# A change to a kernel

A Trainium2 kernel in raw Bass. Each change is traced through the code before it is run; then its result is given, and at the end why.

## The inputs

From the reference program:

~~~python
kernel_name = 'mk_seq_postln_d1_jaxref_r8_73e5c8'
~~~

The reference program's inputs, by name, type and shape:

~~~text
L0_attn_x: float32 [2, 1024, 256]
L0_attn_w_dkv: float32 [256, 64]
L0_attn_w_kr: float32 [256, 64]
L0_attn_w_uk: float32 [64, 2048]
L0_attn_w_uv: float32 [64, 2048]
L0_attn_w_dq: float32 [256, 192]
L0_attn_w_qr: float32 [192, 1024]
L0_attn_w_uq: float32 [192, 2048]
L0_attn_w_o: float32 [2048, 256]
L0_ffn_w1: float32 [682, 256]
L0_ffn_w3: float32 [682, 256]
L0_ffn_w2: float32 [256, 682]
~~~

## The kernel

This version passes the check below. Parts that the changes do not touch are left out, as marked.

~~~python
import math
from contextlib import ExitStack
import numpy as np
import concourse.bass as bass
from concourse import mybir
B, S, D = 2, 1024, 256
H, DR, DN, DV = 16, 64, 128, 128
KVR, QR = 64, 192
HID = 682
THETA = 10000.0
EPS = 1e-5
P = 128
QT = S // P
KT = S // P
KC = D // P
PAIRS = H // 2
HALF = S // 2
GROUPS = 4
HT = -(-HID // P)
# ... lines 20 to 23 left out
TILES = 4 * 4
EXP0, PT0, LO0, PV0, OUT0, ROW0, Y0, STORED0, READ0 = 2, 4, 2, 1, 1, 1, 2, 1, 1
# ... lines 26 to 31 left out
def build(nc, x, w_dkv, w_kr, w_uk, w_uv, w_dq, w_qr, w_uq, w_o, w1, w3, w2, cos, sin, out):
    F = mybir.dt.float32
    R = mybir.dt.float32r
    F16 = mybir.dt.float16
    I32 = mybir.dt.int32
    ALU = mybir.AluOpType
    ACT = mybir.ActivationFunctionType
    AX = mybir.AxisListType
    SCALE = 1.0 / math.sqrt(DR + DN)
    x_v = x.rearrange("b (t p) d -> b p t d", p=P)
# ... lines 42 to 47 stand in the diff
            return ctx.enter_context(nc.semaphore(name))
        def sb(stack, name, shape, dt):
            return stack.enter_context(nc.sbuf_tensor(name, shape, dt))
        base = -(-nc.sbuf_base // 64) * 64
        arena = sb(ctx, "arena", [P, (nc.sbuf_usable_end - base) // 4 - 32], F)
        top = [0]
        def lay(start, *tensors):
            made, at = [], start
            for name, shape, dt in tensors:
                made.append(nc.alloc_sbuf_tensor_at(name, shape, dt, offset=base + at))
# ... lines 58 to 69 stand in the diff
            ("minus_half", [P, 4], F),
            ("nmax", [P, 4], F), ("den", [P, 2, 2, 4], F), ("rden", [P, 2, 2, 4], F),
# ... lines 72 to 83 stand in the diff
        (PT_hi, PT_lo), _ = lay(SHARED_AT, ("PT_hi", [P, 2, 2, KT, HALF], F16), ("PT_lo", [P, 2, 2, KT, HALF], F16))
        (xq, xT, tcos, tsin, wkr, wkv, wdq, wdq_b), WORK_AT = lay(
            SHARED_AT, ("xq", [P, QT, D], F), ("xT", [P, KC, S], F), ("tcos", [P, S], F), ("tsin", [P, S], F),
            ("wkr", [P, KC, DR], F), ("wkv", [P, KC, P], F), ("wdq", [P, KC, P], F),
            ("wdq_b", [P, KC, 2, QR - P], F))
        (cq_hi, cq_lo, cq_s), MUL_AT = lay(
            WORK_AT, ("cq_hi", [P, S], R), ("cq_lo", [P, S], R),
            ("cq_s", [P, S], R))
# ... lines 92 to 105 stand in the diff
        (ones, asum), AT = lay(AT, ("ones", [P, P], F), ("asum", [P, 4], F))
        assert AT <= HEAD_AT
        (tern,), AT = lay(HEAD_AT, ("tern", [P, W], R))
        (below,), AT = lay(AT, ("below", [P, HT * D], F))
        assert AT <= SHARED_AT
        (w13, w2n, wT, AT_sb), _ = lay(
            WORK_AT, ("w13", [P, 2, HT, D], F), ("w2n", [P, KC, HT * P], F), ("wT", [P, 2, QR + 2 * KVR], F),
            ("AT", [P, 2, 2, P], F))
        ff = (w13[:, 0, :, :].rearrange("p t d -> p (t d)"), w13[:, 1, :, :].rearrange("p t d -> p (t d)"),
              w2n[:, :, :].rearrange("p t h -> p (t h)"))
        assert top[0] <= 4 * arena.shape[1], (top[0], 4 * arena.shape[1])
        Sa = ctx.enter_context(nc.psum_tensor("Sa", [P, S], F))
        Sb = ctx.enter_context(nc.psum_tensor("Sb", [P, S], F))
        Ta = ctx.enter_context(nc.psum_tensor("Ta", [P, HALF], F))
        Tb = ctx.enter_context(nc.psum_tensor("Tb", [P, HALF], F))
        Oa = ctx.enter_context(nc.psum_tensor("Oa", [P, HALF], F))
        Ob = ctx.enter_context(nc.psum_tensor("Ob", [P, HALF], F))
        SS, TS, OS = (Sa, Sb), (Ta, Tb), (Oa, Ob)
        SQ = (Sa[:, 0:HALF], Sa[:, HALF:S], Sb[:, 0:HALF], Sb[:, HALF:S])
        Y_BANKS = (SQ[2], SQ[3], SQ[2], SQ[3], SQ[2], SQ[3], Ta[:, :], Tb[:, :])
        FF = (SQ[2], SQ[3], Ta[:, :], Tb[:, :])
        held = sem("held")
        const_ready = sem("const_ready")
        w_qk_in = (sem("w_qk_in0"), sem("w_qk_in1"))
        w_o_in = (sem("w_o_in0"), sem("w_o_in1"), sem("w_o_in2"))
# ... lines 131 to 137 stand in the diff
        ff_tern, ff_ps, ff_sb, ff_out = sem("ff_tern"), sem("ff_ps"), sem("ff_sb"), sem("ff_out")
        proj_in = sem("proj_in")
        w_small = sem("w_small")
        xT_ps, xT_sb = sem("xT_ps"), sem("xT_sb")
        kv_ps, cqa_ps, cqb_ps = sem("kv_ps"), sem("cqa_ps"), sem("cqb_ps")
        k_lat, k_step, k_hi = sem("k_lat"), sem("k_step"), sem("k_hi")
        v_ps, v_hi = sem("v_ps"), sem("v_hi")
        cq_hid, cq_lod = sem("cq_hid"), sem("cq_lod")
        q_ps, rope_mul, rope_sum, lat_out = sem("q_ps"), sem("rope_mul"), sem("rope_sum"), sem("lat_out")
        turned_out = (sem("even_out"), sem("odd_out"))
        q_split_hi, q_split_lo = sem("q_split_hi"), sem("q_split_lo")
        scores_ready, max_ready, exp_done = sem("scores_ready"), sem("max_ready"), sem("exp_done")
# ... lines 150 to 156 stand in the diff
        h_ps, silu_done, gate_done = sem("h_ps"), sem("silu_done"), sem("gate_done")
        ghi_done, glo_done, y_ps, y_res = sem("ghi_done"), sem("glo_done"), sem("y_ps"), sem("y_res")
        y_ready, y_out, y_stored = sem("y_ready"), sem("y_out"), sem("y_stored")
        y_read = sem("y_read")
        block = ctx.enter_context(nc.Block())
        def hold(eng, s, value):
            eng.wait_ge(s, value)
            eng.sem_inc(held, 1)
        @block.sync
        def _(sp):
            def absorbed_weights(part, heads):
                cols = slice(heads[0] * DN, heads[1] * DN)
                sp.dma_start(wuq_a[:, cols], w_uq[0:P, cols]).then_inc(w_qk_in[part], 16)
                sp.dma_start(wuq_b[:, cols], w_uq[P:QR, cols]).then_inc(w_qk_in[part], 16)
                sp.dma_start(wuk[:, cols], w_uk[:, cols]).then_inc(w_qk_in[part], 16)
                sp.dma_start(wuv[:, cols], w_uv[:, cols]).then_inc(w_qk_in[part], 16)
            def output_weights(part, heads):
                sp.dma_start(wo[:, heads[0]:heads[1], :], wo_v[:, heads[0]:heads[1], :]).then_inc(w_o_in[part], 16)
# ... lines 175 to 179 left out
            sp.wait_ge(pad_ready, 3)
            for i, w in enumerate((w1, w3)):
                sp.dma_start(w13[:, i, 0:HT - 1, :],
                             w[0:(HT - 1) * P, :].rearrange("(t p) d -> p t d", p=P)).then_inc(w_ff_in, 16)
                sp.dma_start(w13[0:LAST, i, HT - 1, :], w[(HT - 1) * P:HID, :]).then_inc(w_ff_in, 16)
            sp.dma_start(w2n[:, :, 0:HID], w2.rearrange("(t p) h -> p t h", p=P)).then_inc(w_ff_in, 16)
            sp.dma_start(wqr[:, 0, :], w_qr[0:P, :]).then_inc(w_qr_in, 16)
            sp.dma_start(wqr[0:64, 1, :], w_qr[P:QR, :]).then_inc(w_qr_in, 16)
            sp.dma_start(wqr[64:128, 1, :], w_qr[P:QR, :]).then_inc(w_qr_in, 16)
            with sp.Fori(0, B) as b:
                sp.wait_ge(pv_done, b * 2 * PAIRS + PV0)
                sp.dma_start(xq[:, :, :], x_v[b]).then_inc(proj_in, 16)
                for kc in range(KC):
                    rows = slice(kc * P, (kc + 1) * P)
                    sp.dma_start(wkr[:, kc, :], w_kr[rows, :]).then_inc(proj_in, 16)
                    sp.dma_start(wkv[:, kc, DR:P], w_dkv[rows, :]).then_inc(proj_in, 16)
                    sp.dma_start(wdq[:, kc, :], w_dq[rows, 0:P]).then_inc(proj_in, 16)
                    for a in range(2):
                        sp.dma_start(wdq_b[:, kc, a, :], w_dq[rows, P:QR]).then_inc(proj_in, 16)
# ... lines 199 to 206 stand in the diff
                        sp.wait_ge(rope_sum, b * 2 * GROUPS + 2 * g + j + 1)
# ... lines 208 to 216 stand in the diff
        @block.gpsimd
        def _(pool):
            nc.gpsimd.memset(ident[:, :], 0.0).then_inc(const_ready, 1)
            nc.gpsimd.memset(ones[:, :], 1.0).then_inc(const_ready, 1)
            nc.gpsimd.memset(minus_half[:, :], -0.5).then_inc(const_ready, 1)
            pool.wait_ge(const_ready, 3)
            nc.gpsimd.affine_select(out=ident[:, :], in_=ident[:, :], compare_op=ALU.not_equal, fill=1.0, base=0,
                                    pattern=[[-1, P]], channel_multiplier=1).then_inc(const_ready, 1)
            for i in range(2):
                nc.gpsimd.memset(w13[:, i, HT - 1, :], 0.0).then_inc(pad_ready, 1)
            nc.gpsimd.memset(w2n[:, :, HID:HT * P], 0.0).then_inc(pad_ready, 1)
            pool.sem_inc(y_stored, STORED0)
            with pool.Fori(0, B) as b:
                def split_low(tile, pair, a):
                    pool.wait_ge(q_split_hi, pair * 2 + a + 1)
                    nc.gpsimd.tensor_tensor(Q_lo[:, a, :], QO[:, tile, :], Q_hi[:, a, :].bitcast(F),
                                            ALU.subtract).then_inc(q_split_lo, 1)
                for g in range(GROUPS):
                    for j, op in enumerate((ALU.subtract, ALU.add)):
# ... lines 236 to 238 left out
                        nc.gpsimd.tensor_tensor(turned[:, j, :], qmul[:, 2 * j, :], qmul[:, 2 * j + 1, :],
                                                op).then_inc(rope_sum, 1)
                    if g == 1:
                        for a in range(2):
                            split_low(a, b * PAIRS, a)
                def widen(group, h):
                    hold(pool, rden_ready, group + 1)
# ... lines 246 to 256 stand in the diff
                pair_pool(0, True, False)
                with pool.Fori(1, PAIRS - 1) as p:
                    pair_pool(p, False, False)
                pair_pool(PAIRS - 1, False, True)
                widen(b * PAIRS * 2 + 2 * PAIRS - 1, 1)
                def power(h, n):
                    pool.wait_ge(ln_step, n)
# ... lines 264 to 269 stand in the diff
                    nc.gpsimd.tensor_tensor(g_lo[:, t, :], gate[:, t % 2, :], g_hi[:, t, :].bitcast(F),
# ... lines 271 to 277 stand in the diff
                low_part(1, 1)
                power(0, b * 4 + 3)
                for t in range(2, HT):
                    low_part(1, t)
                    if t == 3:
                        store(0)
                power(1, b * 4 + 4)
                store(1)
                pool.wait_ge(y_out, b * 32 + 32)
                pool.sem_inc(y_stored, 1)
        @block.scalar
        def _(act_):
            def copy(o, i, scale=1.0):
                return nc.scalar.activation(o, i, ACT.Copy, scale=scale)
            act_.sem_inc(exp_done, EXP0)
            act_.sem_inc(row_ready, ROW0)
            def weights_out(h):
                act_.wait_ge(wt_ps, h + 1)
                if h >= 2:
                    act_.wait_ge(prod_ps, h - 1)
                copy(wT[:, h % 2, :], TS[h % 2][:, 0:QR + 2 * KVR]).then_inc(wt_sb, 1)
            def products_out(j):
                act_.wait_ge(prod_ps, 2 * j + 2)
                if j >= 2:
                    act_.wait_ge(back_ps, j - 1)
                bank = OS[j % 2]
                copy(AT_sb[:, j % 2, 0, :], bank[:, 0:P])
                copy(AT_sb[:, j % 2, 1, :].rearrange("p (c r) -> p c r", c=2),
                     bank[:, P:QR].unsqueeze(1).broadcast_to([P, 2, QR - P])).then_inc(at_sb, 1)
            def product_high(j):
                act_.wait_ge(back_ps, j + 1)
                tile = 4 * (j // 2) + 2 + j % 2
                copy(Wq_hi[:, tile, :, :], SQ[j % 2][:, 0:256].rearrange("p (c m) -> p c m", c=2)).then_inc(prod_hi, 1)
# ... lines 311 to 316 left out
            def rotary_high(j, c):
                act_.wait_ge(w_qr_in, 48)
                src = wqr[:, c, :].rearrange("p (g m two) -> p two g m", two=2, m=P)[:, j]
                copy(Wq_hi[:, j::4, c, :], src).then_inc(qr_hi, 1)
            weights_out(0)
            weights_out(1)
            for h in range(H):
# ... lines 324 to 327 left out
                if h in (9, 10):
                    absolute_sum(h - 8)
                if h >= 12:
                    rotary_high((h - 12) // 2, h % 2)
                if h + 2 < H:
                    weights_out(h + 2)
            product_high(PAIRS - 1)
# ... lines 335 to 340 stand in the diff
                act_.wait_ge(proj_in, b * 208 + 208)
                copy(wkv[:, :, 0:DR].rearrange("p c (two i) -> p c two i", two=2),
                     wkr[:, :, :].rearrange("p c (i two) -> p c two i", two=2)).then_inc(w_small, 1)
                for n in range(4):
                    act_.wait_ge(xT_ps, b * 4 + n + 1)
                    copy(xT[:, n % 2, n // 2 * HALF:(n // 2 + 1) * HALF], (Oa[:, :], Ob[:, :], SQ[0], SQ[1])[n]).then_inc(xT_sb, 1)
# ... lines 347 to 358 stand in the diff
                def split_high(tile, pair, a, free):
                    if free is not None:
# ... lines 361 to 368 stand in the diff
                        act_.wait_ge(q_ps, b * 4 * GROUPS + 4 * g + 3 + i)
                        for n in range(2):
                            for a in range(2):
                                bank = (TS, OS)[i][n]
                                copy(QO[64:128, 4 * g + 2 * i + a, n * HALF:(n + 1) * HALF],
                                     bank[64 * a:64 * a + 64, :]).then_inc(lat_out, 1)
                    if g == 1:
# ... lines 376 to 379 left out
                        for a in range(2):
                            split_high(a, b * PAIRS, a, None)
                def exponent(tile, n):
                    act_.wait_ge(max_ready, tile + 1)
                    act_.wait_ge(pt_ps, tile * 2 + 2)
                    nc.scalar.activation(probs[:, n % 2, :], SS[n % 2][:, :], ACT.Exp, bias=nmax[:, n % 4:n % 4 + 1],
                                         accum_out=den[:, n // 8 % 2, n // 4 % 2, n % 4:n % 4 + 1]).then_inc(exp_done, 1)
# ... lines 387 to 391 left out
                def row_out(group):
                    act_.wait_ge(row_ps, group + 1)
                    act_.wait_ge(out_ready, group + 1)
                    copy(rden_row[:, :], Ob[:, :]).then_inc(row_ready, 1)
                def pair_act(p, first, last):
                    pair = b * PAIRS + p
# ... lines 398 to 420 left out
                def silu(h, t):
# ... lines 422 to 426 left out
                    nc.scalar.activation(act[:, t % 2, :], bank, ACT.Silu, scale=ffs[:, 0:1]).then_inc(silu_done, 1)
                def gate_high(h, t):
                    act_.wait_ge(gate_done, b * 2 * HT + HT * h + t + 1)
                    if h == 1 and t == 0:
                        act_.wait_ge(y_ps, b * 8 + 4)
                    copy(g_hi[:, t, :], gate[:, t % 2, :]).then_inc(ghi_done, 1)
# ... lines 433 to 442 left out
                for t in range(2, HT):
                    silu(1, t)
                    gate_high(1, t)
        @block.vector
        def _(dve):
            dve.sem_inc(pt_lo, LO0)
            dve.sem_inc(out_ready, OUT0)
            dve.sem_inc(y_ready, Y0)
# ... lines 451 to 461 stand in the diff
                dve.wait_ge(ff_step, 1)
                nc.vector.tensor_scalar(ffs[:, 3:6], ffs[:, 0:3], 0.5, None, ALU.mult).then_inc(ff_step, 1)
                nc.vector.tensor_tensor(ffs[:, 6:7], ffs[:, 1:2], ffs[:, 2:3], ALU.mult).then_inc(ff_step, 1)
                dve.wait_ge(ff_step, 3)
            def ternary_weight(i):
                if i:
                    dve.wait_ge(ff_tern, i)
                nc.vector.tensor_scalar(below[:, :], ff[i], -1.0, ffs[:, 3 + i:4 + i], ALU.mult, ALU.is_gt).then_inc(ff_step, 1)
                dve.wait_ge(ff_step, 4 + i)
                nc.vector.scalar_tensor_tensor(ff[i], ff[i], ffs[:, 3 + i:4 + i], below[:, :], ALU.is_gt,
                                               ALU.subtract).then_inc(ff_tern, 1)
            for j in range(PAIRS):
                product_low(j)
                if j == 3:
                    dve.wait_ge(w_ff_in, 80)
                    dve.wait_ge(pad_ready, 3)
                    nc.vector.tensor_reduce(asum[:, 0:1], ff[0], AX.X, ALU.add,
# ... lines 479 to 482 left out
                    ternary_weight(j - 5)
            for j in range(2):
                for c in range(2):
                    dve.wait_ge(qr_hi, 2 * j + c + 1)
                    src = wqr[:, c, :].rearrange("p (g m two) -> p two g m", two=2, m=P)[:, j]
                    nc.vector.tensor_tensor(Wq_lo[:, j::4, c, :], src, Wq_hi[:, j::4, c, :].bitcast(F),
# ... lines 489 to 494 stand in the diff
                nc.vector.tensor_tensor(kmul[0:32, 1, :], Sa[32:64, :], tsin[32:64, :], ALU.mult).then_inc(k_step, 1)
                dve.wait_ge(k_step, K0 + 2)
                nc.vector.tensor_tensor(Kf[0:32, :], kmul[0:32, 0, :], kmul[0:32, 1, :], ALU.subtract).then_inc(k_step, 1)
                nc.vector.tensor_tensor(Kf[32:64, :], kmul[32:64, 0, :], kmul[32:64, 1, :], ALU.add).then_inc(k_step, 1)
                dve.wait_ge(cq_hid, b * 3 + 1)
                nc.vector.scalar_tensor_tensor(cq_lo[:, :], Sb[:, :], SCALE, cq_hi[:, :].bitcast(F), ALU.mult,
                                               ALU.subtract).then_inc(cq_lod, 1)
                dve.wait_ge(cq_hid, b * 3 + 3)
                for n in range(2):
                    low = cq_s[64:128, n * HALF:(n + 1) * HALF]
                    nc.vector.scalar_tensor_tensor(low, TS[n][64:128, :], SCALE, low.bitcast(F), ALU.mult,
                                                   ALU.subtract).then_inc(cq_lod, 1)
# ... lines 507 to 510 left out
                nc.vector.tensor_scalar(vscale[64:128, 1:2], vscale[64:128, 0:1], 1e-30, None, ALU.max).then_inc(k_step, 1)
# ... lines 512 to 515 left out
                nc.vector.reciprocal(vscale[64:128, 2:3], vscale[64:128, 0:1]).then_inc(k_step, 1)
                nc.vector.tensor_scalar(vscale[64:128, 3:4], vscale[64:128, 0:1], 1.0 / (PROB_UP * VAL_UP), None,
                                        ALU.mult).then_inc(k_step, 1)
                dve.wait_ge(k_step, K0 + 9)
                nc.vector.tensor_copy(vscale[0:64, 3:4], vscale[64:128, 3:4])
                nc.vector.tensor_scalar(kmul[64:128, 0, :], Kf[64:128, :], vscale[64:128, 2:3], VAL_UP, ALU.mult,
                                        ALU.mult).then_inc(k_step, 1)
                dve.wait_ge(k_hi, b + 1)
                nc.vector.tensor_tensor(K_lo[:, :], Kf[:, :], K_hi[:, :].bitcast(F), ALU.subtract).then_inc(k_step, 1)
                dve.wait_ge(v_hi, b + 1)
                nc.vector.tensor_tensor(V_lo[:, :, :], Oa[:, :].rearrange("p (k c) -> p k c", k=KT), V_hi[:, :, :],
                                        ALU.subtract).then_inc(cq_lod, 1)
                dve.wait_ge(k_step, K0 + 11)
                for g in range(GROUPS):
                    for j, (tile, table, dst) in enumerate(((0, tcos, 0), (0, tsin, 2), (1, tsin, 1), (1, tcos, 3))):
# ... lines 531 to 534 left out
                        nc.vector.tensor_tensor(qmul[:, dst, :], SS[tile][:, :], table[:, :], ALU.mult).then_inc(rope_mul, 1)
                def maximum(tile, n):
                    dve.wait_ge(scores_ready, tile + 1)
                    nc.vector.tensor_reduce(nmax[:, n % 4:n % 4 + 1], SS[n % 2][:, :], AX.X, ALU.max,
                                            negate=True).then_inc(max_ready, 1)
                def transposed_low(tile, n):
                    for j in range(2):
                        dve.wait_ge(pt_hi, tile * 2 + j + 1)
                        place = (slice(None), 1 - n // 8, n // 4 % 2, slice(4 * j, 4 * j + 4), slice(n % 4 * P, n % 4 * P + P))
                        nc.vector.scalar_tensor_tensor(PT_lo[place], TS[j][:, :].rearrange("p (k q) -> p k q", k=4),
                                                       PROB_UP, PT_hi[place], ALU.mult, ALU.subtract).then_inc(pt_lo, 1)
                def reciprocal(group, h):
                    dve.wait_ge(exp_done, EXP0 + group * 8 + 8)
                    nc.vector.reciprocal(rden[:, h], den[:, h]).then_inc(rden_ready, 1)
# ... lines 549 to 555 stand in the diff
                    t0 = pair * TILES
                    for n in range(TILES):
                        h = n // 8
                        if n % 8 == 0:
                            if not first:
                                normalise(pair * 2 + h - 2, p * 2 - 2, h)
                            if not (first and h == 0):
                                reciprocal(pair * 2 + h - 1, 1 - h)
                        if not (last and n >= TILES - 2):
                            maximum(t0 + n + 2, n + 2)
                        transposed_low(t0 + n, n)
                for n in range(2):
                    maximum(b * PAIRS * TILES + n, n)
# ... lines 569 to 572 left out
                pair_dve(PAIRS - 1, False, True)
                group = b * PAIRS * 2 + 2 * PAIRS
                normalise(group - 2, 2 * PAIRS - 2, 0)
                reciprocal(group - 1, 1)
                def statistics(t, n):
                    nc.vector.bn_stats(stats[:, t, :], tok(res, t)).then_inc(att_res, 1)
                    hold(dve, att_res, n + 2)
                    nc.vector.bn_aggr(mv[:, t, :], stats[:, t, :]).then_inc(att_res, 1)
                def add_eps(h, n):
                    dve.wait_ge(att_res, n)
                    nc.vector.tensor_scalar(ve[:, 4 * h:4 * h + 4], mv[:, 4 * h:4 * h + 4, 1], EPS, None,
                                            ALU.add).then_inc(ln_step, 1)
                A0 = b * 48
# ... lines 586 to 592 stand in the diff
                def first_norm(h):
                    dve.wait_ge(ln_pow, b * 4 + h + 1)
# ... lines 595 to 601 stand in the diff
                def x1_low(h):
                    for c in range(KC):
                        dve.wait_ge(x1T_hid, b * 4 + 2 * h + c + 1)
                        nc.vector.tensor_tensor(x1T_lo[h][:, c, :], TS[c][:, :], x1T_hi[h][:, c, :].bitcast(F),
                                                ALU.subtract).then_inc(x1T_lod, 1)
                def gate_tile(h, t):
                    u = b * 2 * HT + HT * h + t
                    dve.wait_ge(silu_done, u + 1)
                    if HT * h + t >= 2:
                        dve.wait_ge(glo_done, u - 1)
                    bank = (Ob[:, :], Sa[:, HALF:S])[t % 2]
                    nc.vector.tensor_tensor(gate[:, t % 2, :], bank, act[:, t % 2, :], ALU.mult).then_inc(gate_done, 1)
                def result_rows(h):
                    for t in range(4 * h, 4 * h + 4):
                        n = A0 + 24 + 3 * t
                        dve.wait_ge(y_ps, b * 8 + t + 1)
                        nc.vector.scalar_tensor_tensor(tok(res, t), Y_BANKS[t][:, 0:D], ffs[:, 6:7],
                                                       tok(x1, t), ALU.mult, ALU.add).then_inc(att_res, 1)
                        dve.wait_ge(att_res, n + 1)
                        statistics(t, n)
                    add_eps(h, A0 + 24 + 12 * h + 12)
                def second_norm(h):
                    dve.wait_ge(ln_pow, b * 4 + 3 + h)
                    for t in range(4 * h, 4 * h + 4):
                        last = nc.vector.tensor_scalar(tok(yo, t), tok(res, t), mv[:, t, 0:1], rstd[:, t:t + 1],
                                                       ALU.subtract, ALU.mult)
                    last.then_inc(y_ready, 1)
# ... lines 629 to 647 left out
        def _(pe):
            mm = nc.tensor.matmul
# ... lines 650 to 652 left out
            def turn_weights(h):
# ... lines 654 to 657 left out
                bank, cols = TS[h % 2], slice(h * DN, (h + 1) * DN)
# ... lines 659 to 679 left out
            def turn_ternary(n):
# ... lines 681 to 683 left out
                for k in range(4):
# ... lines 685 to 689 left out
                    last = nc.tensor.transpose(FF[n % 4][:, k * P:(k + 1) * P], src, ident[:, :])
# ... lines 691 to 707 left out
            with pe.Fori(0, B) as b:
                pe.wait_ge(proj_in, b * 208 + 208)
                for n in range(4):
                    for t in range(4):
                        last = nc.tensor.transpose((Oa[:, :], Ob[:, :], SQ[0], SQ[1])[n][:, t * P:(t + 1) * P],
# ... lines 713 to 715 left out
                def project(outs, lhs, signal):
                    for n in range(2):
                        if signal is kv_ps:
                            pe.wait_ge(xT_sb, b * 4 + n + 3)
                        for kc in range(KC):
                            last = mm(outs[n], lhs(kc), xT[:, kc, n * HALF:(n + 1) * HALF],
# ... lines 722 to 728 left out
                def turn_values():
                    hold(pe, k_step, b * 11 + 10)
                    for k in range(KT):
                        last = nc.tensor.transpose(Oa[:, k * KVR:(k + 1) * KVR], kmul[64:128, 0, k * P:(k + 1) * P],
# ... lines 733 to 736 left out
                for g in range(GROUPS):
                    for j in range(4):
# ... lines 739 to 752 left out
                        terms = ((Wq_hi[:, t, 0, :], cq_hi), (Wq_hi[:, t, 0, :], cq_lo), (Wq_lo[:, t, 0, :], cq_hi),
                                 (Wq_hi[:, t, 1, :], cq_s), (Wq_lo[:, t, 1, :], cq_s))
                        for k, (w, c) in enumerate(terms):
# ... lines 756 to 761 left out
                            for n in range(2):
                                last = mm(outs[n], w, c[:, n * HALF:(n + 1) * HALF], start=(k == 0), stop=(k == 4))
                        last.then_inc(q_ps, 1)
                def scores(tile, n, pair):
# ... lines 766 to 768 left out
                    pe.wait_ge(exp_done, tile + 1)
                    bank = SS[n % 2]
                    for k, (w, c) in enumerate(((Q_hi, K_hi), (Q_hi, K_lo), (Q_lo, K_hi))):
                        for m in range(2):
                            last = mm(bank[:, m * HALF:(m + 1) * HALF], w[:, a, q:q + P], c[:, m * HALF:(m + 1) * HALF],
                                      start=(k == 0), stop=(k == 2))
                    last.then_inc(scores_ready, 1)
                def transpose_probs(tile, n):
                    pe.wait_ge(exp_done, EXP0 + tile + 1)
                    for j in range(2):
                        pe.wait_ge(pt_lo, tile * 2 + j + 1)
                        for k in range(4):
                            last = nc.tensor.transpose(TS[j][:, k * P:(k + 1) * P],
                                                       probs[:, n % 2, (4 * j + k) * P:(4 * j + k + 1) * P], ident[:, :])
                        last.then_inc(pt_ps, 1)
                def values(group, h, k):
                    if k == 0:
                        pe.wait_ge(pt_lo, LO0 + group * 16 + 16)
                        pe.wait_ge(out_ready, group + 1)
                    for i, (v, pt) in enumerate(((V_hi, PT_hi), (V_lo, PT_hi), (V_hi, PT_lo))):
                        for a in range(2):
                            last = mm(Oa[64 * a:64 * a + 64, :], v[:, k, :], pt[:, 1 - h, a, k, :],
                                      start=(k == 0 and i == 0), stop=(k == KT - 1 and i == 2))
                    if k == KT - 1:
                        last.then_inc(pv_done, 1)
                def sums_to_rows(group):
                    pe.wait_ge(wide_ready, group + 1)
                    pe.wait_ge(row_ready, group + 1)
                    for t in range(4):
                        last = nc.tensor.transpose(Ob[:, t * P:(t + 1) * P], rden_wide[:, t], ident[:, :])
                    last.then_inc(row_ps, 1)
                def pair_pe(p, first, last):
                    pair = b * PAIRS + p
                    t0 = pair * TILES
                    for n in range(TILES):
                        if not (last and n >= TILES - 2):
                            scores(t0 + n + 2, (n + 2) % TILES, pair + (n + 2) // TILES)
                        transpose_probs(t0 + n, n)
                        if not (first and n < 8):
                            values(pair * 2 + n // 8 - 1, 1 - n // 8, n % 8)
                            if n % 8 == 2:
                                sums_to_rows(pair * 2 + n // 8 - 1)
                pe.wait_ge(k_step, b * 11 + 11)
                pe.wait_ge(rope_mul, b * 4 * GROUPS + 4 * GROUPS)
                for n in range(2):
                    scores(b * PAIRS * TILES + n, n, b * PAIRS)
                pe.wait_ge(lat_out, b * 8 * GROUPS + 8 * GROUPS)
                pair_pe(0, True, False)
                with pe.Fori(1, PAIRS - 1) as p:
# ... lines 818 to 836 stand in the diff
                        pe.wait_ge(x1T_lod, b * 4 + 2)
                    else:
                        pe.wait_ge(pt_lo, LO0 + b * 2 * TILES * PAIRS + 2 * TILES * PAIRS)
                    for c in range(KC):
                        for t in range(4):
                            last = nc.tensor.transpose(TS[c][:, t * P:(t + 1) * P],
                                                       tok(x1, 4 * h + t)[:, c * P:(c + 1) * P], ident[:, :])
                    last.then_inc(x1T_ps, 1)
                def hidden(h, t):
                    u = b * 2 * HT + HT * h + t
                    if HT * h + t >= 2:
                        pe.wait_ge(gate_done, u - 1)
                    elif t == 0:
                        pe.wait_ge(row_ready, ROW0 + b * 2 * PAIRS + 2 * PAIRS)
                    else:
                        pe.wait_ge(att_res, b * 48 + 3 * 5 + 1)
                    banks = ((Oa[:, :], Ob[:, :]), SQ[0:2])[t % 2]
                    for i in range(2):
                        for k in range(4):
                            w = TT[:, (i * 2 * HT + k // 2 * HT + t) * P:(i * 2 * HT + k // 2 * HT + t + 1) * P]
                            last = mm(banks[i], w, (x1T_hi, x1T_lo)[k % 2][h][:, k // 2, :], start=(k == 0), stop=(k == 3))
                    last.then_inc(h_ps, 1)
                def down(tiles, waits):
                    for i in range(HT):
                        if waits:
                            pe.wait_ge(glo_done, b * 2 * HT + HT * (tiles[0] // 4) + i + 1)
                        w = TT[:, 4 * HT * P + i * D:4 * HT * P + (i + 1) * D]
                        for u in tiles:
                            if i == 0 and u < 6:
                                pe.wait_ge(att_res, b * 48 + (24 if u < 2 else 24 + 3 * (u - 2) + 1))
                            for k in range(2):
                                last = mm(Y_BANKS[u][:, 0:D], (g_hi, g_lo)[k][:, i, u % 4 * P:u % 4 * P + P], w,
# ... lines 869 to 883 stand in the diff
                hidden(0, 1)
                turn_x1(1)
                for t in range(2, HT):
                    hidden(0, t)
                pe.wait_ge(x1T_lod, b * 4 + 4)
                hidden(1, 0)
# ... lines 890 to 892 left out
                for t in range(2, HT):
# ... lines 894 to 907 left out
        args.append(nc.dram_tensor(name, a.shape, mybir.dt.from_np(a.dtype), kind="ExternalInput").ap())
# ... lines 909 to 912 left out
~~~

## The check

Each version is built for the chip and then run in the instruction-level simulator with its race detector on. The run must end, and the outputs must be finite and agree with the reference within bounds. A version can fail by a data race, a semaphore race, a deadlock, NaN or inf, wrong values, a read of memory that it has not written, or a refusal by the build. The simulator fills memory that was never written with NaN and refuses most reads of bytes that still belong to an earlier tile.

## Change 1, to the kernel above

~~~diff
--- before.py
+++ after.py
@@ -42,6 +42,7 @@
     out_v = out.rearrange("b (t p) d -> b p t d", p=P)
     wo_v = w_o.rearrange("(h n) d -> n h d", n=DV)
     ternary = nc.dram_tensor("ternary", [P, W], F, kind="Internal").ap()
+    wvo_low = nc.dram_tensor("wvo_low", [P, PAIRS * D], F, kind="Internal").ap()
     ctx = ExitStack()
     with ctx:
         def sem(name):
@@ -58,12 +59,13 @@
                 at += -(-math.prod(shape[1:]) * (2 if dt == F16 else 4) // 64) * 64
             top[0] = max(top[0], at)
             return made, at
-        ((ident, Wq_hi, Wq_lo, Wvo, K_hi, K_lo, V_hi, V_lo, vscale, ffs, minus_half,
-          nmax, den, rden, rden_wide, rden_row, stats, mv, ve, rstd), QO_AT) = lay(
+        (ident, Wq_hi, Wq_lo, Wvo_hi), K_AT = lay(
             0, ("ident", [P, P], F),
             ("Wq_hi", [P, H, 2, P], R), ("Wq_lo", [P, H, 2, P], R),
-            ("Wvo", [P, PAIRS, D], F),
-            ("K_hi", [P, S], R), ("K_lo", [P, S], R),
+            ("Wvo_hi", [P, PAIRS, D], R))
+        (K_hi, K_lo, V_hi, V_lo, vscale, ffs, minus_half, nmax, den, rden, rden_wide, rden_row, stats, mv, ve,
+         rstd), QO_AT = lay(
+            K_AT, ("K_hi", [P, S], R), ("K_lo", [P, S], R),
             ("V_hi", [P, KT, KVR], F16), ("V_lo", [P, KT, KVR], F16),
             ("vscale", [P, 4], F),
             ("ffs", [P, 8], F),
@@ -72,12 +74,9 @@
             ("rden_wide", [P, 4, 2, KVR], F),
             ("rden_row", [P, HALF], F),
             ("stats", [P, QT, 6], F), ("mv", [P, QT, 2], F), ("ve", [P, QT], F), ("rstd", [P, QT], F))
+        (Wvo_lo,), _ = lay(K_AT, ("Wvo_lo", [P, PAIRS, D], R))
         (QO,), HEAD_AT = lay(QO_AT, ("QO", [P, H, S], F))
-        def rows_in(slot):
-            return QO[:, slot:slot + 3:2, :].rearrange("p s (t d) -> p s t d", d=D)
-        xr, res, x1, yo = rows_in(1), rows_in(5), rows_in(9), rows_in(13)
-        def tok(rows, t):
-            return rows[:, t // 4, t % 4, :]
+        (O_parts,), _ = lay(QO_AT, ("O_parts", [P, H, S], R))
         (Q_hi, Q_lo, probs), SHARED_AT = lay(
             HEAD_AT, ("Q_hi", [P, 2, S], R), ("Q_lo", [P, 2, S], R), ("probs", [P, 2, S], F))
         (TT,), _ = lay(HEAD_AT, ("TT", [P, W], R))
@@ -92,14 +91,26 @@
         (qmul,), _ = lay(MUL_AT, ("qmul", [P, 4, S], F))
         (Kf, kmul), _ = lay(MUL_AT, ("Kf", [P, S], F), ("kmul", [P, 2, S], F))
         (turned,), _ = lay(SHARED_AT, ("turned", [P, 2, S], F))
-        (x1T_hi0, x1T_lo0, g_hi, g_lo), _ = lay(
-            WORK_AT, ("x1T_hi0", [P, KC, HALF], R), ("x1T_lo0", [P, KC, HALF], R),
-            ("g_hi", [P, HT, HALF], R), ("g_lo", [P, HT, HALF], R))
+        PT_BYTES = KT * S * 2
+        (res1,), AT = lay(WORK_AT, ("res1", [P, 4, D], F))
+        assert AT <= SHARED_AT + 2 * PT_BYTES
+        (xr, res0, x1a), _ = lay(
+            SHARED_AT + 3 * PT_BYTES, ("xr", [P, QT, D], F), ("res0", [P, 4, D], F), ("x1a", [P, 4, D], F))
+        (x1b, x1T_hi0, x1T_lo0), AT = lay(
+            SHARED_AT + 2 * PT_BYTES, ("x1b", [P, 4, D], F), ("x1T_hi0", [P, KC, HALF], R),
+            ("x1T_lo0", [P, KC, HALF], R))
+        assert AT <= SHARED_AT + 3 * PT_BYTES
+        def tok(halves, t):
+            return halves[t // 4][:, t % 4, :]
+        xr_h, res, x1 = (xr[:, 0:4, :], xr[:, 4:8, :]), (res0, res1), (x1a, x1b)
+        act = QO[:, 0, :].rearrange("p (t q) -> p t q", t=2)
+        gate = QO[:, 2, :].rearrange("p (t q) -> p t q", t=2)
         (x1T_hi1,), _ = lay(QO_AT + 4 * S, ("x1T_hi1", [P, KC, HALF], R))
         (x1T_lo1,), _ = lay(QO_AT + 3 * 4 * S, ("x1T_lo1", [P, KC, HALF], R))
+        (g_hi, g_lo), AT = lay(QO_AT + 4 * 4 * S, ("g_hi", [P, HT, HALF], R), ("g_lo", [P, HT, HALF], R))
+        assert AT <= QO_AT + 14 * 4 * S
+        yo = tuple(QO[:, 14 + h, :].rearrange("p (t d) -> p t d", d=D) for h in range(2))
         x1T_hi, x1T_lo = (x1T_hi0, x1T_hi1), (x1T_lo0, x1T_lo1)
-        act = QO[:, 0, :].rearrange("p (t q) -> p t q", t=2)
-        gate = QO[:, 2, :].rearrange("p (t q) -> p t q", t=2)
         (wuq_a, wuq_b, wuk, wuv, wo, wqr), AT = lay(
             QO_AT, ("wuq_a", [P, H * DN], F), ("wuq_b", [QR - P, H * DN], F), ("wuk", [KVR, H * DN], F),
             ("wuv", [KVR, H * DV], F), ("wo", [P, H, D], F), ("wqr", [P, 2, H * DR], F))
@@ -131,7 +142,8 @@
         w_qr_in, w_ff_in = sem("w_qr_in"), sem("w_ff_in")
         pad_ready = sem("pad_ready")
         wt_ps, wt_sb = sem("wt_ps"), sem("wt_sb")
-        prod_ps, at_sb, wvo_sb, back_ps = sem("prod_ps"), sem("at_sb"), sem("wvo_sb"), sem("back_ps")
+        prod_ps, at_sb, back_ps = sem("prod_ps"), sem("at_sb"), sem("back_ps")
+        wvo_hid, wvo_sb, wvo_out = sem("wvo_hid"), sem("wvo_sb"), sem("wvo_out")
         prod_hi, prod_lo = sem("prod_hi"), sem("prod_lo")
         qr_hi, qr_lo = sem("qr_hi"), sem("qr_lo")
         ff_sum, abs_done, ff_mean, ff_step = sem("ff_sum"), sem("abs_done"), sem("ff_mean"), sem("ff_step")
@@ -150,7 +162,8 @@
         pt_ps, pt_hi, pt_lo = sem("pt_ps"), sem("pt_hi"), sem("pt_lo")
         pv_done, rden_ready, row_ps, row_ready = sem("pv_done"), sem("rden_ready"), sem("row_ps"), sem("row_ready")
         wide_ready = sem("wide_ready")
-        out_ready = sem("out_ready")
+        out_ready, out_hi, out_lo = sem("out_ready"), sem("out_hi"), sem("out_lo")
+        wvo_in = sem("wvo_in")
         xr_in, tt_in = sem("xr_in"), sem("tt_in")
         att_ps, att_res, ln_step, ln_pow = sem("att_ps"), sem("att_res"), sem("ln_step"), sem("ln_pow")
         x1_ready, x1T_ps, x1T_hid, x1T_lod = sem("x1_ready"), sem("x1T_ps"), sem("x1T_hid"), sem("x1T_lod")
@@ -199,8 +212,6 @@
                 sp.dma_start(tcos[:, :], cos).then_inc(proj_in, 16)
                 sp.dma_start(tsin[:, :], sin).then_inc(proj_in, 16)
                 for g in range(GROUPS):
-                    if g == 1:
-                        hold(sp, y_ready, b * 2 + Y0)
                     if g == 3:
                         hold(sp, y_stored, b + STORED0)
                     for j in range(2):
@@ -208,9 +219,11 @@
                         for s in range(4):
                             sp.dma_start(QO[32 * j:32 * j + 32, 4 * g + s, :],
                                          turned[32 * s:32 * s + 32, j, :]).then_inc(turned_out[j], 16)
-                sp.wait_ge(q_split_lo, b * H + 4)
-                for h in range(2):
-                    sp.dma_start(xr[:, h, :, :], x_v[b][:, 4 * h:4 * h + 4, :]).then_inc(xr_in, 16)
+                hold(sp, scores_ready, b * TILES * PAIRS + TILES * PAIRS)
+                sp.wait_ge(wvo_out, 16)
+                sp.dma_start(Wvo_lo[:, :, :].rearrange("p j d -> p (j d)").bitcast(F), wvo_low).then_inc(wvo_in, 16)
+                sp.wait_ge(pv_done, b * 2 * PAIRS + PV0 + 2 * PAIRS - 1)
+                sp.dma_start(xr[:, :, :], x_v[b]).then_inc(xr_in, 16)
                 sp.wait_ge(ff_out, 16)
                 sp.wait_ge(pt_ps, b * 2 * TILES * PAIRS + 2 * TILES * PAIRS + PT0)
                 sp.dma_start(TT[:, :].bitcast(F), ternary).then_inc(tt_in, 16)
@@ -246,11 +259,25 @@
                     src = rden[:, h].rearrange("p a t -> p t a").unsqueeze(3).broadcast_to([P, 4, 2, KVR])
                     nc.gpsimd.tensor_scalar(rden_wide[:, :, :, :], src, 1.0, 1.0, ALU.mult,
                                             ALU.mult).then_inc(wide_ready, 1)
+                def split_out(group, pair_row, h, last):
+                    cols = slice(h * HALF, (h + 1) * HALF)
+                    hold(pool, out_ready, OUT0 + group + 1)
+                    if last:
+                        nc.gpsimd.tensor_scalar(O_parts[:, pair_row, cols], QO[:, pair_row + 1, cols], 1.0, 1.0,
+                                                ALU.mult, ALU.mult).then_inc(out_hi, 1)
+                    else:
+                        nc.gpsimd.tensor_copy(O_parts[:, pair_row, cols], QO[:, pair_row + 1, cols]).then_inc(out_hi, 1)
+                    hold(pool, out_hi, group + 1)
+                    nc.gpsimd.tensor_tensor(O_parts[:, pair_row + 1, cols], QO[:, pair_row + 1, cols],
+                                            O_parts[:, pair_row, cols].bitcast(F), ALU.subtract).then_inc(out_lo, 1)
                 def pair_pool(p, first, last):
                     pair = b * PAIRS + p
                     if not first:
                         widen(pair * 2 - 1, 1)
+                        split_out(pair * 2 - 2, p * 2 - 2, 0, False)
                     widen(pair * 2, 0)
+                    if not first:
+                        split_out(pair * 2 - 1, p * 2 - 2, 1, False)
                     if not last:
                         for a in range(2):
                             split_low(p * 2 + 2 + a, pair + 1, a)
@@ -264,6 +291,7 @@
                     nc.gpsimd.tensor_tensor(rstd[:, 4 * h:4 * h + 4], ve[:, 4 * h:4 * h + 4], minus_half[:, :],
                                             ALU.pow).then_inc(ln_pow, 1)
                 for h in range(2):
+                    split_out(b * PAIRS * 2 + 2 * PAIRS - 2 + h, 2 * PAIRS - 2, h, True)
                     power(h, b * 4 + h + 1)
                 def low_part(h, t):
                     pool.wait_ge(ghi_done, b * 2 * HT + HT * h + t + 1)
@@ -271,7 +299,7 @@
                                             ALU.subtract).then_inc(glo_done, 1)
                 def store(h):
                     pool.wait_ge(y_ready, b * 2 + h + 1 + Y0)
-                    nc.gpsimd.dma_start(out_v[b][:, 4 * h:4 * h + 4, :], yo[:, h, :, :]).then_inc(y_out, 16)
+                    nc.gpsimd.dma_start(out_v[b][:, 4 * h:4 * h + 4, :], yo[h]).then_inc(y_out, 16)
                 for t in range(HT):
                     low_part(0, t)
                 low_part(1, 0)
@@ -335,6 +363,8 @@
             for n in range(9):
                 act_.wait_ge(ff_ps, n + 1)
                 copy(tern[:, n * HALF:(n + 1) * HALF], FF[n % 4]).then_inc(ff_sb, 1)
+            act_.wait_ge(wvo_sb, PAIRS)
+            act_.dma_start(wvo_low, Wvo_lo[:, :, :].rearrange("p j d -> p (j d)").bitcast(F)).then_inc(wvo_out, 16)
             act_.wait_ge(ff_sb, 9)
             act_.dma_start(ternary, tern[:, :].bitcast(F)).then_inc(ff_out, 16)
             with act_.Fori(0, B) as b:
@@ -347,12 +377,14 @@
                 act_.wait_ge(kv_ps, b + 1)
                 copy(Kf[64:128, :], Sa[64:128, :]).then_inc(k_lat, 1)
                 act_.wait_ge(cqa_ps, b + 1)
+                act_.wait_ge(y_ready, b * 2 + Y0)
                 copy(cq_hi[:, :], Sb[:, :], SCALE).then_inc(cq_hid, 1)
                 act_.wait_ge(cqb_ps, b + 1)
                 for n in range(2):
                     copy(cq_s[:, n * HALF:(n + 1) * HALF], TS[n][:, :], SCALE).then_inc(cq_hid, 1)
                 act_.wait_ge(k_lat, b + 1)
                 act_.wait_ge(k_step, b * 11 + 4)
+                act_.wait_ge(wvo_out, 16)
                 copy(K_hi[:, :], Kf[:, :]).then_inc(k_hi, 1)
                 act_.wait_ge(v_ps, b + 1)
                 copy(V_hi[:, :, :], Oa[:, :].rearrange("p (k c) -> p k c", k=KT)).then_inc(v_hi, 1)
@@ -361,8 +393,6 @@
                         act_.wait_ge(scores_ready, free)
                     copy(Q_hi[:, a, :], QO[:, tile, :]).then_inc(q_split_hi, 1)
                 for g in range(GROUPS):
-                    if g == 1:
-                        act_.wait_ge(y_ready, b * 2 + Y0)
                     if g == 3:
                         act_.wait_ge(y_stored, b + STORED0)
                     for i in range(2):
@@ -451,11 +481,14 @@
             dve.sem_inc(y_read, READ0)
             def product_low(j):
                 dve.wait_ge(at_sb, j + 1)
-                nc.vector.tensor_copy(Wvo[:, j, :], OS[j % 2][:, 256:512]).then_inc(wvo_sb, 1)
+                nc.vector.tensor_copy(Wvo_hi[:, j, :], OS[j % 2][:, 256:512]).then_inc(wvo_hid, 1)
                 dve.wait_ge(prod_hi, j + 1)
                 tile = 4 * (j // 2) + 2 + j % 2
                 nc.vector.tensor_tensor(Wq_lo[:, tile, :, :], SQ[j % 2][:, 0:256].rearrange("p (c m) -> p c m", c=2),
                                         Wq_hi[:, tile, :, :].bitcast(F), ALU.subtract).then_inc(prod_lo, 1)
+                dve.wait_ge(wvo_hid, j + 1)
+                nc.vector.tensor_tensor(Wvo_lo[:, j, :], OS[j % 2][:, 256:512], Wvo_hi[:, j, :].bitcast(F),
+                                        ALU.subtract).then_inc(wvo_sb, 1)
             def ternary_scales():
                 dve.wait_ge(ff_mean, 1)
                 nc.vector.tensor_scalar(ffs[:, 0:3], Sb[:, 0:3], 1.0 / (HID * D), None, ALU.mult).then_inc(ff_step, 1)
@@ -489,6 +522,7 @@
                                             ALU.subtract).then_inc(qr_lo, 1)
             with dve.Fori(0, B) as b:
                 K0 = b * 11
+                dve.wait_ge(y_ready, b * 2 + Y0)
                 dve.wait_ge(kv_ps, b + 1)
                 nc.vector.tensor_tensor(kmul[0:64, 0, :], Sa[0:64, :], tcos[0:64, :], ALU.mult)
                 nc.vector.tensor_tensor(kmul[32:64, 1, :], Sa[0:32, :], tsin[0:32, :], ALU.mult).then_inc(k_step, 1)
@@ -549,7 +583,7 @@
                 def normalise(group, pair_row, h):
                     dve.wait_ge(pv_done, PV0 + group + 1)
                     dve.wait_ge(row_ready, ROW0 + group + 1)
-                    nc.vector.scalar_tensor_tensor(QO[:, pair_row, h * HALF:(h + 1) * HALF], Oa[:, :], vscale[:, 3:4],
+                    nc.vector.scalar_tensor_tensor(QO[:, pair_row + 1, h * HALF:(h + 1) * HALF], Oa[:, :], vscale[:, 3:4],
                                                    rden_row[:, :], ALU.mult, ALU.mult).then_inc(out_ready, 1)
                 def pair_dve(p, first, last):
                     pair = b * PAIRS + p
@@ -586,7 +620,7 @@
                 def attention_rows(h):
                     for t in range(4 * h, 4 * h + 4):
                         dve.wait_ge(att_ps, b * 8 + t + 1)
-                        nc.vector.tensor_tensor(tok(res, t), SQ[t % 4][:, 0:D], tok(xr, t), ALU.add).then_inc(att_res, 1)
+                        nc.vector.tensor_tensor(tok(res, t), SQ[t % 4][:, 0:D], tok(xr_h, t), ALU.add).then_inc(att_res, 1)
                         dve.wait_ge(att_res, A0 + 3 * t + 1)
                         statistics(t, A0 + 3 * t)
                     add_eps(h, A0 + 12 * h + 12)
@@ -595,7 +629,7 @@
                     for t in range(4 * h, 4 * h + 4):
                         nc.vector.tensor_scalar(tok(x1, t), tok(res, t), mv[:, t, 0:1], rstd[:, t:t + 1],
                                                 ALU.subtract, ALU.mult).then_inc(x1_ready, 1)
-                dve.wait_ge(xr_in, b * 32 + 32)
+                dve.wait_ge(xr_in, b * 16 + 16)
                 attention_rows(0)
                 first_norm(0)
                 normalise(group - 1, 2 * PAIRS - 2, 1)
@@ -818,19 +852,26 @@
                     pair_pe(p, False, False)
                 pair_pe(PAIRS - 1, False, True)
                 group = b * PAIRS * 2 + 2 * PAIRS - 1
-                def project_out(t):
-                    if t < 4:
-                        pe.wait_ge(exp_done, EXP0 + b * TILES * PAIRS + TILES * PAIRS)
-                    else:
-                        pe.wait_ge(att_res, b * 48 + 3 * (t - 4) + 1)
-                    for j in range(PAIRS):
-                        if t in (0, 4) and j == PAIRS - 2:
-                            pe.wait_ge(out_ready, OUT0 + b * 2 * PAIRS + 2 * PAIRS - 2 + t // 4)
-                        if t in (0, 4) and j == PAIRS - 1:
-                            pe.wait_ge(out_ready, OUT0 + b * 2 * PAIRS + 2 * PAIRS - 1 + t // 4)
-                        last = mm(SQ[t % 4][:, 0:D], QO[:, 2 * j, t * P:(t + 1) * P], Wvo[:, j, :],
-                                  start=(j == 0), stop=(j == PAIRS - 1))
-                    last.then_inc(att_ps, 1)
+                def project_out(tiles):
+                    h = tiles[0] // 4
+                    for js in (range(PAIRS - 1), (PAIRS - 1,)):
+                        pe.wait_ge(out_lo, b * 2 * PAIRS + (2 * PAIRS - 2 if js[0] == 0 else 2 * PAIRS - 1 + h))
+                        for t in tiles:
+                            if js[0] == 0:
+                                if t < 4:
+                                    pe.wait_ge(exp_done, EXP0 + b * TILES * PAIRS + TILES * PAIRS)
+                                else:
+                                    pe.wait_ge(att_res, b * 48 + 3 * (t - 4) + 1)
+                            terms = [(O_parts[:, 2 * j + lo, t * P:(t + 1) * P], Wvo_hi[:, j, :])
+                                     for j in js for lo in range(2)]
+                            terms += [(O_parts[:, 2 * j, t * P:(t + 1) * P], Wvo_lo[:, j, :]) for j in js]
+                            for k, (o, w) in enumerate(terms):
+                                if t == 0 and k == 2 * (PAIRS - 1):
+                                    pe.wait_ge(wvo_in, b * 16 + 16)
+                                last = mm(SQ[t % 4][:, 0:D], o, w, start=(js[0] == 0 and k == 0),
+                                          stop=(js[0] > 0 and k == len(terms) - 1))
+                            if js[0] > 0:
+                                last.then_inc(att_ps, 1)
                 def turn_x1(h):
                     pe.wait_ge(x1_ready, b * 8 + 4 * h + 4)
                     if h:
@@ -869,15 +910,14 @@
                                           start=(i == 0 and k == 0), stop=(i == HT - 1 and k == 1))
                             if i == HT - 1:
                                 last.then_inc(y_ps, 1)
-                project_out(0)
+                project_out((0, 1))
                 sums_to_rows(group)
-                for t in range(1, 4):
-                    project_out(t)
+                project_out((2, 3))
                 for k in range(KT):
                     values(group, 1, k)
                 turn_x1(0)
-                for t in range(4, QT):
-                    project_out(t)
+                project_out((4, 5))
+                project_out((6, 7))
                 pe.wait_ge(tt_in, b * 16 + 16)
                 pe.wait_ge(x1T_lod, b * 4 + 2)
                 hidden(0, 0)
~~~

### Trace

1. Hunks in order.
- DRAM tensor `wvo_low`.
- `Wvo` becomes `Wvo_hi` (R); `Wvo_lo` aliases `K_hi`/`K_lo` at `K_AT`; `O_parts` aliases `QO` as R.
- `xr`, `res0/1`, `x1a/b` move into the PT area and `x1T_*0` move within it; `g_hi/g_lo` go to QO rows 4 to 9, `yo` to rows 14 and 15.
- Semaphores `wvo_hid`, `wvo_out`, `out_hi`, `out_lo`, `wvo_in` are added.
- SP: the g == 1 `y_ready` hold goes; a `Wvo_lo` reload is added; `xr` becomes one late DMA.
- Pool: `split_out`. `store` uses `yo[h]`.
- ACT: stores `wvo_low`, waits `y_ready` earlier, waits `wvo_out` before `K_hi`.
- DVE: `product_low` makes hi and lo; a `y_ready` wait is added; `normalise` writes row `pair_row + 1`; the `xr_in` count is 16.
- PE: `project_out` takes two tiles, in two passes of three-term products.

2. Layout in bytes from SHARED_AT. `PT_BYTES` = 8·1024·2 = 16384, one slot. PT_hi fills 0..32768 and PT_lo 32768..65536; the store index `1 - n // 8` puts h=0 in slot 1 and h=1 in slot 0. WORK_AT = 8192+8192+4096+4096+512+1024+1024+1024 = 28160. So `res1` is 28160..32256 (PT_hi slot 1), `x1b` 32768..36864, `x1T_hi0` 36864..40960, `x1T_lo0` 40960..45056 (PT_lo slot 0), `xr` 49152..57344, `res0` ..61440, `x1a` ..65536 (PT_lo slot 1). The asserts hold. `Wvo_lo` is 8192 bytes, exactly `K_hi` plus `K_lo`, so the resident total does not grow.

3. Does the late `xr` load overwrite PT data still needed? It waits `pv_done >= b*16 + PV0 + 15`, so groups 0 to 14 are finished. The remaining group 15 is h=1 and reads `pt[:, 0]`, slot 0. `res0` and `x1a`, also slot 1, are written after `att_ps`, which follows `values(14)` on PE. `x1T_hi0` in slot 0 follows `x1T_ps`; `turn_x1(0)` is issued after `values(group, 1, k)`, and matmuls complete in program order as the Trainium skill states for TensorE. `x1b` and `res1` wait on tiles 4 and up, later still. These are ordered.

4. Next batch over the same bytes. SP prefetches `xq` to `wdq_b` into 0..28160, below `res1`. `cq_hi` lands on `res1`; ACT now waits `y_ready, b * 2 + Y0`, and for b=1 that is 4, both `second_norm` halves, the last readers of `res`. `cq_lo` overlaps `x1b`; its DVE write waits `cq_hid`, and PE's transposes of `x1b` precede `cqa_ps`. `cq_s` and `Kf` overlap `x1T_hi0/lo0`; their writers wait `cqb_ps` or `kv_ps`, after all `hidden` matmuls. `kmul` and `qmul` reach into `xr`, whose reader is DVE, and DVE has the added `y_ready` wait. For b=0 the initial Y0=2 meets it, so nothing blocks.

5. QO rows. Normalise writes row 2p+1, Pool puts hi in row 2p, then lo in place over row 2p+1. Are these q rows spent? Q of pair p goes through `split_high` and `split_low` before its scores; its normalise follows its `pv_done`. In `split_out`, `hold(pool, out_ready, OUT0 + group + 1)` orders the read, and `hold(pool, out_hi, group + 1)` orders hi before the subtract. The in-place subtract uses identical addresses element by element. Counts: for p=1 the groups are 0 and 1, for p=6 groups 10 and 11, then 12 and 13 at p=7 and 14 and 15 in the tail: 16 a batch, in order.

6. Could `split_out` in Pool's queue block the pair loop? At pair p, Pool runs widen(2p−1), split_out(2p−2), widen(2p), split_out(2p−1), split_low. DVE at n=0 does normalise(2p−2) and then reciprocal(2p−1); at n=8 normalise(2p−1), then reciprocal(2p). So each split's input precedes the adjacent widen's input. `split_low` of the next pair is needed by PE at n=14, while DVE's n=8 needs only PE values through n=7. No cycle appears.

7. Tail. `project_out((0, 1))` first waits out_lo ≥ 14, then 15. Group 14's split follows widen(15), which needs reciprocal(15), after normalise(14); none needs project_out. `power(0)` needs `att_ps` 1 to 4, hence out_lo 15, already given. Group 15's split follows `power(0)`; normalise(15) comes after `first_norm(0)` on DVE, and values(15) follow project_out((2, 3)) on PE. Tiles 4 to 7 wait 14 and then 16. This advances to the end.

8. PSUM in the two-pass product: tiles 0 and 1 use SQ[0] and SQ[1], separate 2 KiB banks. `start` is only at `js[0] == 0 and k == 0`, `stop` at the last pass's k=2. The Trainium skill's hazard of two open groups clearing one another applies within one bank and quadrant, so it does not occur. Reuse by tiles 4 to 7 waits `att_res` 3(t−4)+1, the read of tile t−4. The k == 14 term of pass one is the first `Wvo_lo` term (7·2 hi/lo products precede it), and there tile 0 waits `wvo_in`; all later uses follow on PE.

9. `Wvo_lo` lifetime. In setup DVE writes it, ACT waits `wvo_sb, PAIRS` and stores it. `K_hi` then waits `wvo_out, 16`; `K_lo` waits `k_hi`. The reload waits `scores_ready` b·128+128, all reads of K, plus `wvo_out`. K of the next batch is written after `kv_ps`, past all project_out. The full 16 means a landed DMA.

10. `product_low` reads `OS[j % 2]` again after `prod_hi`. `wvo_sb` is now raised after that second read, so a guard using it still covers both. PE's wait on that bank is in left-out lines.

11. QO reuse. `act`, `gate`, `x1T_hi1/lo1` (rows 0 to 3), g rows 4 to 9 and `yo` are written only after `h_ps` or later, past project_out. With the g == 1 hold gone, rope DMAs into rows 4 to 7 meet old `g_hi/g_lo`, last read by PE `down`; `rope_sum` follows the next batch's `q_ps`. Rows 14 and 15 keep the g == 3 `y_stored` hold.

12. Legality: GpSimd touches SBUF only; `product_low`'s subtract has one PSUM input; both matmul operands are R. The DMA into a bitcast F view matches what `TT` does. `xr_in` is one DMA, 16 per batch.

13. No failure was found. The riskiest new access is the `Wvo_lo` reload over K, closed by `hold(sp, scores_ready, ...)` and `pe.wait_ge(wvo_in, ...)`. The unseen PE guard on OS leaves some doubt. The forecast is that the version passes.

Verdict before the run: it passes the check (chance of passing: 81 in 100).

### Result

The version passed the check.

## Why change 1 passed

A near version deadlocked:

~~~text
DeadlockException: Deadlock detected!
simulate(): machine quiescent with 11 timeline(s) still parked — deadlock:
  Core 0: DVE waits for PL, PL waits for DVE.
  The program has branches, so an instruction said to be still to come may never run.
  Core 0: DVE is stuck at I-2916 (TensorScalarPtr, kernel.py:631): ln_pow (Sem172) is 0 and must be >= 1. PL I-495 (TensorTensor, kernel.py:293) would add 1, but comes 5 instructions after I-487, where PL is stuck; 3 more instructions would add to it.
[cut]
~~~

From that version to this one:

~~~diff
--- before.py
+++ after.py
@@ -287,6 +287,4 @@
                 pair_pool(PAIRS - 1, False, True)
                 widen(b * PAIRS * 2 + 2 * PAIRS - 1, 1)
-                for h in range(2):
-                    split_out(b * PAIRS * 2 + 2 * PAIRS - 2 + h, 2 * PAIRS - 2, h, True)
                 def power(h, n):
                     pool.wait_ge(ln_step, n)
@@ -294,4 +292,5 @@
                                             ALU.pow).then_inc(ln_pow, 1)
                 for h in range(2):
+                    split_out(b * PAIRS * 2 + 2 * PAIRS - 2 + h, 2 * PAIRS - 2, h, True)
                     power(h, b * 4 + h + 1)
                 def low_part(h, t):
~~~

The place most easily broken is Pool's tail. The rule comes from the code: each wait on an in-order queue must need only increments reachable without that queue's later instructions.

`split_out` for group 15 holds on `out_ready` at OUT0 + 16 = 17. That increment comes from `normalise(group - 1, 2 * PAIRS - 2, 1)`, which DVE reaches only after `first_norm(0)`. `first_norm(0)` waits `ln_pow` ≥ 1, raised by Pool's `power(0, ...)`. So `power(0)` must stand before the second split, yet after the first: its `ln_step` needs `att_ps` 4, hence `out_lo` 15, which the split of group 14 completes. The passing loop alternates `split_out`, `power`, `split_out`, `power`, the order that meets both needs.

The near version ran both splits before either `power`. Its message shows DVE at I-2916, a TensorScalarPtr, with `ln_pow` 0 where 1 is needed, and the Pool increment at I-495 behind I-487, where Pool is stuck. I-487 is likely the `hold(pool, out_ready, OUT0 + group + 1)` of group 15; the message names only "PL waits for DVE". The two hunks move only that split.

PE closes the rest: the last-pair pass of tiles 0 to 3 waits for `out_lo` 15, while 16 is asked only from tile 4 on.

On a chip. No chip run of this version is shown, and a pass in the simulator leaves that open.

The trace in hindsight. Step 7 decided it: it set the split of group 15 after `power(0)` and `normalise(15)` after `first_norm(0)`, and counted `out_lo` as 14, 15, then 14, 16. The recount agrees. Step 13 ranked the `Wvo_lo` reload as riskiest, while the near run broke in the Pool order of step 7. Step 10 left PE's guard on `OS` to unprinted lines, and the copies into `x1T_hi1` in step 11 are unprinted too; the pass settles those doubts for the simulator's checks only.

To carry over. When a new in-order stage is added to a queue that also feeds a later step of its own producer, trace the kernel tail for each half: every wait must be met without an increment that stands later on the same queue.
